# TensorE attention loop: pt_ready waits of the attention-times-V accumulation, and the place of the third transpose group

A Trainium2 kernel in raw Bass, reviewed for correctness before it was run.

## The reference

~~~python
import numpy as np
import jax
import jax.numpy as jnp
def _softmax(x, axis=-1):
    return jax.nn.softmax(x, axis=axis)
def _gelu(x):
    return jax.nn.gelu(x, approximate=True)
def _silu(x):
    return jax.nn.silu(x)
def _sigmoid(x):
    return jax.nn.sigmoid(x)
def _layernorm(x, axis=-1, eps=1e-05):
    m = jnp.mean(x, axis=axis, keepdims=True)
    v = jnp.var(x, axis=axis, keepdims=True)
    return (x - m) / jnp.sqrt(v + eps)
def _scatter_add(tgt, idx, src, axis=0):
    return tgt.at[idx].add(src)
def _segment_sum(src, seg, n):
    return jax.ops.segment_sum(src, seg, n)
kernel_name = 'mk_seq_postln_d1_jaxref_r8_41ce86'
def setup_inputs(seed: int=0):
    np.random.seed(seed)
    _w = jnp.asarray
    def _L0_attn_setup():
        import jax, jax.numpy as jnp
        import numpy as np
        HEADS = 16
        DIM_HEAD = 64
        B, T, C = (4, 256, 128)
        def apply_rope(x):
            d = x.shape[-1]
            seq_len = x.shape[1]
            inv_freq = 1.0 / 10000.0 ** (jnp.arange(0, d, 2, dtype=jnp.float32) / d)
            pos = jnp.arange(seq_len, dtype=jnp.float32)
            ang = pos[:, None] * inv_freq[None, :]
            sin = jnp.sin(ang)[None]
            cos = jnp.cos(ang)[None]
            x1, x2 = (x[..., 0::2], x[..., 1::2])
            rot = jnp.stack([x1 * cos - x2 * sin, x1 * sin + x2 * cos], axis=-1)
            return rot.reshape(x.shape)
        key = jax.random.key(seed)
        ks = jax.random.split(key, 6)
        inner = HEADS * DIM_HEAD
        w = 0.02
        return {'x': jax.random.normal(ks[0], (B, T, C), dtype=jnp.float32), 'Wq': jax.random.normal(ks[1], (C, inner), dtype=jnp.float32) * w, 'Wk': jax.random.normal(ks[2], (C, inner), dtype=jnp.float32) * w, 'Wv': jax.random.normal(ks[3], (C, inner), dtype=jnp.float32) * w, 'Wo': jax.random.normal(ks[4], (inner, C), dtype=jnp.float32) * w, 'bo': jnp.zeros((C,), dtype=jnp.float32)}
    _L0_attn_in = _L0_attn_setup()
    def _L0_ffn_setup():
        import jax, jax.numpy as jnp
        import numpy as np
        B, S, H, E, K, I = (4, 256, 128, 8, 2, 512)
        GATE_EPS = 1e-06
        LN_EPS = 1e-05
        key = jax.random.key(seed)
        k0, k1, k2, k3 = jax.random.split(key, 4)
        x = jax.random.normal(k0, (B, S, H), jnp.float32)
        gate_w = jax.random.normal(k1, (E, H), jnp.float32) * np.float32(np.sqrt(2.0 / (H + E)))
        expert_bias = jnp.zeros((E,), jnp.float32)
        w_up = jax.random.normal(k2, (E, I, H), jnp.float32) * np.float32(np.sqrt(2.0 / (H + I)))
        w_down = jax.random.normal(k3, (E, H, I), jnp.float32) * np.float32(np.sqrt(2.0 / (H + I)))
        return {'x': x, 'gate_w': gate_w, 'expert_bias': expert_bias, 'w_up': w_up, 'w_down': w_down}
    _L0_ffn_in = _L0_ffn_setup()
    _d = {'L0_attn_x': _L0_attn_in['x'], 'L0_attn_Wq': _L0_attn_in['Wq'], 'L0_attn_Wk': _L0_attn_in['Wk'], 'L0_attn_Wv': _L0_attn_in['Wv'], 'L0_attn_Wo': _L0_attn_in['Wo'], 'L0_attn_bo': _L0_attn_in['bo'], 'L0_ffn_gate_w': _L0_ffn_in['gate_w'], 'L0_ffn_expert_bias': _L0_ffn_in['expert_bias'], 'L0_ffn_w_up': _L0_ffn_in['w_up'], 'L0_ffn_w_down': _L0_ffn_in['w_down']}
    _x0 = _d['L0_attn_x']
    _d['L0_attn_x'] = jax.random.normal(jax.random.fold_in(jax.random.key(seed), 1), (8, 512, 128), dtype=_x0.dtype)
    del _x0
    return _d
def reference(L0_attn_x, L0_attn_Wq, L0_attn_Wk, L0_attn_Wv, L0_attn_Wo, L0_attn_bo, L0_ffn_gate_w, L0_ffn_expert_bias, L0_ffn_w_up, L0_ffn_w_down):
    def _L0_attn_ref(x, Wq, Wk, Wv, Wo, bo):
        import jax, jax.numpy as jnp
        import numpy as np
        HEADS = 16
        DIM_HEAD = 64
        B, T, C = (4, 256, 128)
        def apply_rope(x):
            d = x.shape[-1]
            seq_len = x.shape[1]
            inv_freq = 1.0 / 10000.0 ** (jnp.arange(0, d, 2, dtype=jnp.float32) / d)
            pos = jnp.arange(seq_len, dtype=jnp.float32)
            ang = pos[:, None] * inv_freq[None, :]
            sin = jnp.sin(ang)[None]
            cos = jnp.cos(ang)[None]
            x1, x2 = (x[..., 0::2], x[..., 1::2])
            rot = jnp.stack([x1 * cos - x2 * sin, x1 * sin + x2 * cos], axis=-1)
            return rot.reshape(x.shape)
        b, t, c = x.shape
        h, d = (HEADS, DIM_HEAD)
        scale = d ** (-0.5)
        def split_heads(z):
            return z.reshape(b, t, h, d).transpose(0, 2, 1, 3).reshape(b * h, t, d)
        q = split_heads(x @ Wq)
        k = split_heads(x @ Wk)
        v = split_heads(x @ Wv)
        q = apply_rope(q)
        k = apply_rope(k)
        sim = jnp.einsum('bid,bjd->bij', q, k) * scale
        causal = jnp.tril(jnp.ones((t, t), dtype=bool))
        sim = jnp.where(causal[None], sim, -jnp.inf)
        attn = jax.nn.softmax(sim, axis=-1)
        out = jnp.einsum('bij,bjd->bid', attn, v)
        out = out.reshape(b, h, t, d).transpose(0, 2, 1, 3).reshape(b, t, h * d)
        return out @ Wo + bo
    def _L0_ffn_ref(x, gate_w, expert_bias, w_up, w_down):
        import jax, jax.numpy as jnp
        import numpy as np
        B, S, H, E, K, I = (4, 256, 128, 8, 2, 512)
        GATE_EPS = 1e-06
        LN_EPS = 1e-05
        logits = jnp.einsum('bsh,eh->bse', x, gate_w) + expert_bias
        weights = jax.nn.softmax(logits, axis=-1)
        top_w, top_i = jax.lax.top_k(weights, K)
        top_w = top_w / (jnp.sum(top_w, axis=-1, keepdims=True) + GATE_EPS)
        sparse_w = jnp.sum(jax.nn.one_hot(top_i, E, dtype=weights.dtype) * top_w[..., None], axis=-2)
        out = jnp.zeros_like(x)
        for e in range(E):
            h = jax.nn.gelu(jnp.einsum('bsh,ih->bsi', x, w_up[e]), approximate=False)
            y = jnp.einsum('bsi,hi->bsh', h, w_down[e])
            out = out + sparse_w[..., e:e + 1] * y
        mu = jnp.mean(out, axis=-1, keepdims=True)
        var = jnp.mean(jnp.square(out - mu), axis=-1, keepdims=True)
        out = (out - mu) * jax.lax.rsqrt(var + LN_EPS)
        return out + x
    x = L0_attn_x
    x = _layernorm(x + _L0_attn_ref(x, L0_attn_Wq, L0_attn_Wk, L0_attn_Wv, L0_attn_Wo, L0_attn_bo), axis=-1)
    x = _layernorm(x + _L0_ffn_ref(x, L0_ffn_gate_w, L0_ffn_expert_bias, L0_ffn_w_up, L0_ffn_w_down), axis=-1)
    return x
_drawn_inputs = setup_inputs
def setup_inputs(seed=0):
    import zlib
    import numpy as np
    out = dict(_drawn_inputs(seed))
    spreads = {'L0_attn_bo': (0.0, 0.1), 'L0_ffn_expert_bias': (0.0, 0.1)}
    factors = {'L0_attn_Wq': 8.0, 'L0_attn_Wk': 8.0}
    for name, (base, spread) in spreads.items():
        noise = np.random.default_rng([zlib.crc32(name.encode()), seed]).standard_normal(out[name].shape)
        drawn = base * np.exp(spread * noise) if base else spread * noise
        out[name] = jnp.asarray(drawn.astype(out[name].dtype))
    for name, factor in factors.items():
        out[name] = (out[name] * factor).astype(out[name].dtype)
    return out
~~~

## The kernel before

This version passed the check below.

Parts that the change does not touch are left out, as marked.

~~~python
import concourse.bass as bass
from concourse import mybir
from contextlib import ExitStack
F32 = mybir.dt.float32
F32R = mybir.dt.float32r
ALU = mybir.AluOpType
ACT = mybir.ActivationFunctionType
AX = mybir.AxisListType
P = 128
B, T, C = 8, 512, 128
D = 64
HEADS = 16
PAIRS = HEADS // 2
E, I = 8, 512
QB = T // P
NT = B * QB
IB = I // P
UNITS = B * PAIRS
BLK = 2 * QB
ORDER = [(0, 3), (1, 3), (0, 2), (1, 2), (0, 0), (1, 0), (0, 1), (1, 1)]
GROUPS = [[3], [2, 0], [1]]
FIRST_OF = [0, 2, 6]
DONE_BY = [2, 6, 8]
VS = 4
VBLOCKS = B * PAIRS // VS * QB
K = 2
def tiles_begun(batches):
    return (batches * T * K + E * (P - 1)) // P
TILES = tiles_begun(B)
TABLE = TILES + -TILES % 4
REGION = B * T + P
SPARE = E * REGION
Y0 = 2 * E * P
SPARES = SPARE + (E - 1) * P
XT, GROUP = 20, 4
HEAD, FRONT = B // 4, B // 2
KNOWN = B - 2
EARLY = (FRONT * T * K - E * (P - 1)) // P
EARLY -= EARLY % GROUP
PARTS = ((0, QB // 2), (QB // 2, QB))
CLASSES = B - FRONT + 1 + len(PARTS)
AB_SEGMENTS, LATE_SEGMENTS = 2 * E, CLASSES * E
COMPLETE = [EARLY + E] * HEAD + [tiles_begun(max(FRONT, b + 1)) for b in range(HEAD, B - 1)]
PART_COMPLETE = [TILES - (QB - end) * K for first, end in PARTS]
DIRECT = 3
FIRST_DIRECT, LAST_ROWS = TILES - DIRECT, (PARTS[-1][1] - PARTS[-1][0]) * P
LAST_ROW = Y0 + (B * T - LAST_ROWS) * K
assert FIRST_DIRECT >= PART_COMPLETE[-2]
BIG = 2.0 ** 20
ROW = C + 2
LN_EPS = 1e-5
SEED, LOGITS_READ, SHIFTED, CHOSEN, RANKS_READ, SLOTS, ROUTE = 5, 6, 8, 19, 24, 32, 32
HIGH_AT, SPLIT_AT = 1, 4
STATS_AT, NORM_AT, TURN_AT, LOGITS_AT, PICK_AT, CHOOSE_AT, RANK_AT, PLACE_AT = 1, 2, 3, 4, 5, 6, 7, 0
HEAD_AT, FRONT_AT = (HEAD + 1) * PAIRS, (FRONT + 1) * PAIRS
SUMS_AT, REST_AT, NEXT_AT = FRONT_AT + 1, FRONT_AT + 2, FRONT_AT + PAIRS
EARLY_AT, TABLE_AT = FRONT_AT + 3, FRONT_AT + 5
BIAS_AT = 4
UP_AT = {58: (4,), 59: (5,), 60: (0, 1), 61: (2, 3), 62: (6, 7)}
POOL_SET = 11
MAGIC = 1.5 * 2.0 ** 23
STEPS_AT, STEPS_SET = 12, 4 + 2 * CLASSES + 1
COUNTED_HEAD, COUNTED_FRONT, COUNTED_EARLY, COUNTED_REST, COUNTED_NEXT = 8, 20, 31, 45, (52, 59)
I32 = mybir.dt.int32
BF16 = mybir.dt.bfloat16
LAST_TURN, LAST_LOGITS, LAST_EXP, LAST_RANK, LAST_TABLE, LAST_SENDS = 3, 4, 5, 7, 11, 7
LAST_COPY, LAST_PADS = 11, {21: (0, 1, 2, 3), 22: (4, 5), 23: (6, 7)}
LOAD_AT = {51: (0, 1), 58: (2, 3), 66: (4,)}
SUM_AT = {42: 0, 43: 1, 50: 2, 52: 3, 58: 4, 61: 5, 69: 6}
ADD_AT = {47: 0, 49: 1, 55: 2, 57: 3, 64: 4, 66: 5}
ROOTS_AT = {45: 0, 53: 1, 62: 2}
REFINE_AT = {46: 0, 54: 1, 63: 2}
FACTORS_AT = {54: (0, HEAD), 63: (HEAD, FRONT)}
MEET_AT, CLEAR_AT = 58, 20
NORM2_AT = {58 + i: (i // QB, i % QB, i % QB + 1) for i in range(HEAD * QB)}
NORM2_AT.update({67 + i: (HEAD, i, i + 1) for i in range(QB // 2)})
POOL_NORMS, LAST_NORMS = (0, 0, 0, 1, 1, 1, 0, 0), QB - PARTS[1][0]
AHEAD, XLEAD, W_LOADS = GROUP, 4, 18
EXPERTS_AT = {W_LOADS - AHEAD + 4 * i: (W_LOADS + 8 * i, min(W_LOADS + 8 * i + 8, TILES)) for i in range((TILES - W_LOADS + 7) // 8)}
EARLY_PLACES_AT = {50: (0, 8), 52: (8, 16), 54: (16, EARLY)}
EARLY_NUMBERS_AT = {51: (0, 8), 53: (8, 16), 55: (16, W_LOADS)}
PLACES_AT = {t: (t, min(t + 8, TILES)) for t in range(EARLY, TILES, 8)}
SPACE = 448
WARM = 9
GATE_EPS = 1e-6
ROOT_SEED = float(0x5F3759DF)
NEWTON = 3
NEG = -3.0e38
HUGE = 3.0e38
def build_block(nc, xT_h, x_h, wqk_h, wv_h, wo_h, bo_h, cos_h, sin_h, gate_h, ebias_h, wup_h, wdown_h, xrows, yrows, out_h):
    ctx = ExitStack()
    with ctx:
        def sb(name, shape, dtype=F32):
            return ctx.enter_context(nc.sbuf_tensor(name, shape, dtype))
        def ps(name, shape=(P, 512)):
            return ctx.enter_context(nc.psum_tensor(name, list(shape), F32))
        def sem(name):
            return ctx.enter_context(nc.semaphore(name))
# ... lines 99 to 125 left out
        V = [shared[:, i * QB * VS * P:(i + 1) * QB * VS * P].rearrange("p (b n) -> p b n", b=QB) for i in (1, 0)]
# ... lines 127 to 129 left out
        PT = [sb(f"PT{i}", [P, 2, QB, T]) for i in range(2)]
        OT = [sb(f"OT{i}", [P, T]) for i in range(2)]
# ... lines 132 to 185 left out
        ROOTS = [[(0, 0, HEAD)], [(0, HEAD, FRONT), (1, 0, HEAD)], [(0, FRONT, KNOWN), (1, HEAD, FRONT)],
# ... lines 187 to 191 left out
        def root_at(norm, batch):
            at = 0
            for part in ROOTS:
                for n, first, end in part:
                    if n == norm and first <= batch < end:
                        return at + QB * (batch - first)
                    at += QB * (end - first)
# ... lines 199 to 207 left out
        SB = [S_all[:, i, :] for i in range(4)]
        TB = ps("TB", (P, 2, 512))
        AO = ps("AO", (P, 2, 512))
        AB, OB = AO[:, 0, :], AO[:, 1, :]
        def v_bank(block):
            return [SB[3][:, :], TB[:, 1, :], AB[:, :], OB[:, :]][block]
        def q_bank(u):
            return AB if u == 0 else OB
        def k_bank(u):
            return SB[2] if u == 0 else TB[:, 0, :] if u == 1 else AB
        def o_bank(u):
            return SB[0] if u == UNITS - 2 else TB[:, 0, :]
        def y_bank(u):
            return (SB[2], SB[3]) if u == UNITS - 1 else (AB, OB)
        def wide(u):
            return S_all[:, 0:2, :] if u == UNITS - 1 else AO if u >= UNITS - 3 else TB
        XB, HB, FB = [AB[:, 0:P], TB[:, 1, 0:P]], SB[0:3], [OB[:, 0:C], TB[:, 0, 0:C]]
        consts_in, rope_in, w0_in = sem("consts_in"), sem("rope_in"), sem("w0_in")
# ... lines 226 to 243 left out
        transposed = sem("transposed")
        pt_ready = sem("pt_ready")
        pv_done = sem("pv_done")
        o_ready = sem("o_ready")
# ... lines 248 to 296 left out
        def wait(eng, semaphore, count):
            if not isinstance(count, int) or count > 0:
                eng.wait_ge(semaphore, count)
        def last_batch(batch):
# ... lines 301 to 304 left out
        def tiles(eng, emit, late=None):
            for t in range(TILES):
                if t == EARLY and late is not None:
                    late()
                emit(t, t % XT, t == 0, t == TILES - 1)
        def values(engine, table, at, n, limit):
            return nc.values_load_multi_w_load_instructions(table[0:1, bass.ds(at, n)], engines=[engine], min_val=0, max_val=limit)[1]
        def sent(b):
            return rows_sent[2] if b >= KNOWN else rows_sent[b % 2]
        def route_bank(b):
            return SB[3]
        def factors_of(b):
            return b // 2 + 1 if b < KNOWN else b - KNOWN + KNOWN // 2 + 1
        ZERO = LATE_SEGMENTS
        def lengths(i):
            return sums[0][:, ZERO + 1 + E * i:ZERO + 1 + E * i + E]
        def prefix(engine, done, n, dst):
            src = 0
            for k in (1, 2, 4, 8, 16, 32):
                if k < n:
                    out = dst[:, 0:n + 1] if 2 * k >= n else sums[1 - src][:, ZERO:ZERO + n + 1]
                    done(engine.tensor_tensor(out, sums[src][:, ZERO:ZERO + n + 1], sums[src][:, ZERO - k:ZERO + n + 1 - k], ALU.add))
                    src = 1 - src
        @block.sync
        def _(sp):
            def attention_loads(u, p, n, batch, first, last):
                if first:
# ... lines 332 to 338 left out
                    for dst, src in ((bo_t, bo_h), (gate_t, gate_h), (ebias_t, ebias_h)):
                        sp.dma_start(dst[:, :], src).then_inc(consts_in, 16)
                if n == 0 and not last_batch(batch):
                    wait(sp, x_high, batch)
                    wait(sp, x_split, batch)
# ... lines 344 to 348 left out
                if first:
                    load_x(0)
                if n == 2 and not last_batch(batch):
                    load_x(batch + 1)
                if 1 <= u < 1 + E:
# ... lines 354 to 357 left out
                if u in UP_AT:
# ... lines 359 to 367 left out
                    for e in UP_AT[u][1:]:
                        load_up(e)
                if n == TURN_AT and batch > 0:
                    copy_rows(batch - 1)
                if u == CLEAR_AT:
# ... lines 373 to 473 left out
        def _(pool):
# ... lines 475 to 607 left out
            def attention(u, p, n, batch, first, last):
                if u == STEPS_AT:
                    set_steps()
                if batch > 1 and n == PLACE_AT + 1:
                    rows_ready(batch - 2)
                if 1 < batch < B - 1 and n > PLACE_AT:
                    send_row(batch - 2, n - 1)
                if last_batch(batch) and PLACE_AT < n <= QB:
                    send_row(batch - 2, 2 * n - 2)
                    send_row(batch - 2, 2 * n - 1)
                if batch > 0 and n == NORM_AT:
                    norm_x1(batch - 1)
                if n == SPLIT_AT and not last_batch(batch):
                    split_x(batch, u)
                if u + 2 < UNITS:
                    rotate_k(u + 2, p)
                    rotate_q(u + 2, p)
                if 1 < batch < B - 1 and n == PAIRS - 1:
                    send_row(batch - 2, n)
                if u == HEAD_AT:
# ... lines 628 to 651 left out
            for choice, (step, count) in enumerate((
                    (maxed, BLK * u), (maxed, BLK * UNITS), (exped, BLK * UNITS), (pt_ready, 3 * u + 3), (pv_done, UNITS),
                    (y_done, UNITS), (y_read, 2 * UNITS), (xT_ready, 2))):
                pool.wait_ge(step, count)
# ... lines 656 to 666 left out
                if t < FIRST_DIRECT - 3:
                    space()
                if t == LAST_SENDS:
                    rows_ready(B - 1)
                    for choice in range(QB * K):
                        send_row(B - 1, choice)
                        space()
            spaces = [0]
            def space():
                wait(pool, spaced, spaces[0])
                nc.gpsimd.memset(k_rot[:, 0:SPACE], 0.0).then_inc(spaced, 1)
                spaces[0] += 1
            tiles(pool, send_y)
            def norm_last(b):
                pool.wait_ge(factors_ready, factors_of(b))
                for i in range(QB * b + QB - POOL_NORMS[b], QB * b + QB):
                    nc.gpsimd.tensor_scalar(f_acc[:, i, :], f_acc[:, i, :], mv2[:, 1, i, 0:1], root_of(1, i),
                                            ALU.subtract, ALU.mult).then_inc(last_normed, 1)
            for b in range(KNOWN):
                norm_last(b)
        @block.tensor
        def _(pe):
            def project(bank, n, which, batch):
                at = (n % 2) * 2 * P + which * P
                if isinstance(batch, int) and batch == 0:
                    return nc.tensor.matmul(bank[:, :], w_stage[n // 2][:, at:at + P], x_first[:, :], start=True, stop=True)
                high, low = (wqk[:, n // 2, i, at:at + P] for i in range(2))
                nc.tensor.matmul(bank[:, :], high, x_hi[batch % 2][:, :], start=True, stop=False)
                nc.tensor.matmul(bank[:, :], low, x_hi[batch % 2][:, :], start=False, stop=False)
                return nc.tensor.matmul(bank[:, :], high, x_lo[batch % 2][:, :], start=False, stop=True)
            def inputs_ready(n, batch):
                if isinstance(batch, int) and batch == 0:
                    pe.wait_ge(w0_in if n == 0 else wqk_in[n // 2], 16)
                    pe.wait_ge(x0_in, 16)
                elif n == 0:
                    pe.wait_ge(w_split, PAIRS // 2)
                    pe.wait_ge(x_split, batch)
            def project_q(u, n, batch):
                inputs_ready(n, batch)
                if u == 2:
                    pe.wait_ge(v_ready, QB)
                elif 2 < u <= VBLOCKS - QB + 2:
                    pe.wait_ge(v_ready, QB + u - 2)
                elif u > 2:
                    pe.wait_ge(y_read, 2 * (u - 3))
                project(q_bank(u), n, 0, batch).then_inc(q_proj, 1)
            def project_k(u, n, batch):
                inputs_ready(n, batch)
                if u == 2:
                    pe.wait_ge(v_ready, 3)
                elif u == 3:
                    pe.wait_ge(k_read, 3)
                elif u > 3:
                    pe.wait_ge(y_read, 2 * (u - 4) + 1)
                project(k_bank(u), n, 1, batch).then_inc(k_proj, 1)
            def project_v(block, bank=None):
                group, i = block // QB, block % QB
                tokens = slice(i * P, i * P + P)
                pairs = slice(group % 2 * VS * P, (group % 2 + 1) * VS * P)
                if bank is None:
                    bank = OB
                    u = block - QB + 1
                    if u == 1:
                        pe.wait_ge(q_read, 3)
                    else:
                        pe.wait_ge(y_read, 2 * (u - 1))
                if group < 3:
                    x = x_first
                    if block == 0:
                        pe.wait_ge(wv_in, 16)
                    if group == 2:
                        x = x_next
                        pe.wait_ge(x_next_in, 16)
                    last = nc.tensor.matmul(bank, x[:, tokens], wv[:, pairs], start=True, stop=True)
                else:
                    if i == 0:
                        pe.wait_ge(x_split, group // 2)
                        pe.wait_ge(wv_split, 2)
                    high, low = x_hi[group // 2 % 2][:, tokens], x_lo[group // 2 % 2][:, tokens]
                    nc.tensor.matmul(bank, high, wv_parts[:, 0, pairs], start=True, stop=False)
                    nc.tensor.matmul(bank, high, wv_parts[:, 1, pairs], start=False, stop=False)
                    last = nc.tensor.matmul(bank, low, wv_parts[:, 0, pairs], start=False, stop=True)
                last.then_inc(v_proj, 1)
            def score(u, p, group):
                for i, qb in enumerate(GROUPS[group]):
                    at = 3 * P * i
                    for h in range(2):
                        half = slice(D * h, D * h + D)
                        nc.tensor.matmul(SB[2 * (group % 2) + h][:, at:at + (qb + 1) * P], qT[p][half, qb * P:qb * P + P],
                                         kT[p][half, 0:(qb + 1) * P], start=True, stop=True).then_inc(scored, 1)
            def transpose(u, p, group):
                pe.wait_ge(exped, BLK * u + DONE_BY[group])
                if group == 0:
                    wait(pe, o_ready, min(u, UNITS - 2))
                    if u == 0:
                        pe.wait_ge(k_read, 2)
                elif group == 2:
                    pe.wait_ge(maxed, min(BLK * (u + 1) + DONE_BY[1], BLK * UNITS))
                elif u == UNITS - 1:
                    pe.wait_ge(o_ready, u)
                    pe.wait_ge(maxed, BLK * UNITS)
                elif wide(u) is TB:
                    pe.wait_ge(pt_ready, 3 * u + 1)
                else:
                    pe.wait_ge(y_read, 2 * u)
                    if u == UNITS - 2:
                        pe.wait_ge(tables_ready, 1)
                to = TB if group == 0 else wide(u)
                for i, qb in enumerate(GROUPS[group]):
                    for h in range(2):
                        j = ORDER.index((h, qb))
                        for kb in range(qb + 1):
                            if group == 2:
                                bank = SB[2][:, (2 * h + kb) * P:(2 * h + kb + 1) * P]
                            else:
                                bank = to[:, h, (3 * i + kb) * P:(3 * i + kb + 1) * P]
                            last = nc.tensor.transpose(bank, Pr[j][:, kb * P:kb * P + P], ident[:, :])
                last.then_inc(transposed, 1)
            def attend(u, p):
                pe.wait_ge(v_ready, QB * (u // VS + 1))
                pe.wait_ge(pt_ready, 3 * u + (1 if u == UNITS - 1 else 2))
                if u == UNITS - 2:
                    pe.wait_ge(maxed, BLK * UNITS)
                for kb in reversed(range(QB)):
                    if kb == 2 and u == UNITS - 1:
                        pe.wait_ge(pt_ready, 3 * u + 2)
                    if kb == 1:
                        pe.wait_ge(pt_ready, 3 * u + 3)
                    for h in range(2):
                        last = nc.tensor.matmul(o_bank(u)[D * h:D * h + D, kb * P:T], V[u // VS % 2][:, kb, u % VS * P + D * h:u % VS * P + D * h + D],
                                                PT[p][:, h, kb, kb * P:T], start=(kb == QB - 1), stop=(kb == 0),
                                                skip_group_check=True)
                last.then_inc(pv_done, 1)
            def project_out(u, p):
                pe.wait_ge(wo_in[p], 16 * (u // 2 + 1))
                pe.wait_ge(o_ready, u + 1)
                if u == UNITS - 1:
                    pe.wait_ge(pt_ready, 3 * UNITS)
                    pe.wait_ge(maxed, BLK * UNITS)
                    pe.wait_ge(routed, ROUTE * (B - 2) + RANKS_READ)
                else:
                    pe.wait_ge(k_read, min(u + 4, UNITS))
                    pe.wait_ge(q_read, min(u + 4, UNITS))
                    if wide(u - 1) is AO:
                        pe.wait_ge(pt_ready, 3 * (u - 1) + 2)
                for i in range(QB):
                    for h in range(2):
                        half = slice(D * h, D * h + D)
                        last = nc.tensor.matmul(y_bank(u)[h][:, i * P:i * P + P], OT[p][half, i * P:i * P + P],
                                                wo[p][half, :], start=True, stop=True)
                last.then_inc(y_done, 1)
            def bank_free(b, u):
                if b == B - 1:
                    pe.wait_ge(y_read, 2 * UNITS)
                else:
                    pe.wait_ge(maxed, BLK * u + DONE_BY[1])
            def transpose_x1(b, u):
                pe.wait_ge(x1_ready, (QB + 1) * (b + 1))
                bank_free(b, u)
                for i in range(QB):
                    last = nc.tensor.transpose(route_bank(b)[:, i * P:i * P + P], pay[b % 2][:, i, 0, 0:C], ident[:, :])
                last.then_inc(x1_tr, 1)
            def logits(b, u):
                pe.wait_ge(x1T_ready, b + 1)
                bank_free(b, u)
                for i in range(QB):
                    last = nc.tensor.matmul(route_bank(b)[:, i * E:i * E + E], x1T[:, i * P:i * P + P], gate_t[:, :],
                                            start=True, stop=True)
                last.then_inc(logits_done, 1)
            def rank(b, u):
                pe.wait_ge(routed, ROUTE * b + CHOSEN)
                bank_free(b, u)
                flat = cc[:, :, :].rearrange("p n e -> p (n e)")
                bank = route_bank(b)
                nc.tensor.matmul(bank[:, 0:QB * E], before_t[:, :], flat, start=True, stop=True)
                nc.tensor.matmul(bank[:, QB * E:2 * QB * E], ones_t[:, :], flat, start=True, stop=True).then_inc(ranked, 1)
            def warm_up():
                pe.wait_ge(zeros_set, 1)
                zeros = PT[0][:, 0, 0, 0:P]
                for i in range(WARM):
                    nc.tensor.matmul(SB[0][:, 0:P], zeros, zeros, start=True, stop=True)
            def attention(u, p, n, batch, first, last):
                if first:
                    warm_up()
                    project_q(0, 0, 0)
                    project_k(0, 0, 0)
                    project_q(1, 1, 0)
                    project_k(1, 1, 0)
                    for block in range(QB - 1):
                        if block == 2:
                            pe.wait_ge(q_read, 1)
                        project_v(block, v_bank(block))
                    pe.wait_ge(pool_set, POOL_SET)
                second = ((n + 2) % PAIRS, batch + 1 if n >= PAIRS - 2 else batch)
                pe.wait_ge(q_ready, u + 1)
                pe.wait_ge(k_ready, u + 1)
                wait(pe, maxed, BLK * u)
                score(u, p, 0)
                if u >= 2:
                    project_out(u - 2, p)
                    pe.wait_ge(pt_ready, 3 * (u - 1))
                elif first:
                    pe.wait_ge(q_read, 2)
                    project_v(QB - 1, v_bank(QB - 1))
                    pe.wait_ge(k_read, 1)
                    pe.wait_ge(v_ready, 1)
                if batch > 0 and n == TURN_AT + 1:
                    pe.wait_ge(x1T_ready, batch)
                if batch > 0 and n == LOGITS_AT + 1:
                    pe.wait_ge(routed, ROUTE * (batch - 1) + LOGITS_READ)
                if batch > 1 and n == 0:
                    pe.wait_ge(routed, ROUTE * (batch - 2) + RANKS_READ)
                if u == TABLE_AT + 1:
                    pe.wait_ge(tables_ready, 1)
                score(u, p, 1)
                pe.wait_ge(maxed, BLK * u + DONE_BY[0])
                score(u, p, 2)
                if not first:
                    transpose(u - 1, 1 - p, 0)
                if u + 2 < UNITS:
                    project_k(u + 2, *second)
                if 1 <= u <= VBLOCKS - QB:
                    project_v(QB + u - 1)
                if not first:
                    transpose(u - 1, 1 - p, 1)
                if batch > 0 and n == TURN_AT:
                    transpose_x1(batch - 1, u)
                if batch > 0 and n == LOGITS_AT:
                    logits(batch - 1, u)
                if batch > 0 and n == RANK_AT:
                    rank(batch - 1, u)
                if u == TABLE_AT:
                    turn_places(0, batch - 1, u)
                if u + 2 < UNITS:
                    project_q(u + 2, *second)
                if not first:
                    transpose(u - 1, 1 - p, 2)
                if not first:
                    attend(u - 1, 1 - p)
            def turn_places(n, b, u):
                pe.wait_ge(places_ready, n + 1)
                bank_free(b, u)
                nc.tensor.transpose(route_bank(b)[0:2, 0:P], places[:, :], ident[:, :]).then_inc(places_turned, 1)
            def transpose_x(t):
                pe.wait_ge(xt_in[t % XT], 16 * (t // XT + 1))
                nc.tensor.transpose(XB[t % 2], xt[t % XT][:, 0:C], ident[:, :]).then_inc(x_tr, 1)
            def up(t):
                if t < W_LOADS:
                    pe.wait_ge(w_tile_in[t % AHEAD], 16 * (t // AHEAD + 1))
                else:
                    pe.wait_ge(w_ready, t - W_LOADS + 1)
                pe.wait_ge(xT_ready, t + 1)
                for ib in range(IB):
                    last = nc.tensor.matmul(HB[t % 3][:, ib * P:ib * P + P], w_tile[t % AHEAD][:, ib * P:ib * P + P], xT[t % 4][:, :],
                                            start=True, stop=True)
                last.then_inc(up_done, 1)
            def down(t, e):
                pe.wait_ge(gelu_done, t + 1)
                if t == TILES - 1:
                    pe.wait_ge(direct_ready, 1)
                else:
                    wait(pe, y_ready, t - 1)
                for ib in range(IB):
                    last = nc.tensor.matmul(FB[t % 2], hT[t % 3][:, ib * P:ib * P + P],
                                            wdown[:, bass.ds(e * IB + ib, 1), :].rearrange("p a c -> p (a c)"),
                                            start=(ib == 0), stop=(ib == IB - 1))
                last.then_inc(down_done, 1)
            def expert(t):
                return pe.value_load(tile_expert[0:1, bass.ds(t, 1)], min_val=0, max_val=E - 1)
            attention_units(attention)
            u = UNITS - 1
            transpose(u, 1, 0)
            project_out(u - 1, 0)
            transpose(u, 1, 1)
            transpose(u, 1, 2)
            pe.wait_ge(y_read, 2 * u - 1)
            transpose_x(0)
            attend(u, 1)
            transpose_x(1)
            up(0)
            transpose_x(2)
            project_out(u, 1)
            def route_last(t):
                b = B - 1
                if t == LAST_TURN:
                    transpose_x1(b, None)
                if t == LAST_LOGITS:
                    logits(b, None)
                if t == LAST_RANK:
                    pe.wait_ge(routed, ROUTE * b + LOGITS_READ)
                    rank(b, None)
                if t == LAST_TABLE:
                    turn_places(1, b, None)
            def ffn(t, s, first, last):
                e = None if first else expert(t - 1)
                if t + 1 < TILES:
                    if t + 1 == 2:
                        pe.wait_ge(y_read, 2 * UNITS - 1)
                    up(t + 1)
                if t + 3 < TILES:
                    transpose_x(t + 3)
                if t == 1:
                    pe.wait_ge(w_in, 16 * 2 * E)
                    pe.wait_ge(y_read, 2 * UNITS - 2)
                if not first:
                    down(t - 1, e)
                route_last(t)
            def last_tables():
                pe.wait_ge(tables_ready, 2)
            tiles(pe, ffn, last_tables)
            down(TILES - 1, expert(TILES - 1))
            def add_direct(t):
                if t == TILES - 1:
                    pe.wait_ge(y_ready, TILES - 2)
                else:
                    pe.wait_ge(direct_ready, t - FIRST_DIRECT + 1)
                pe.wait_ge(met, t - FIRST_DIRECT + 1)
                for i in range(*PARTS[1]):
                    at = (i - PARTS[1][0]) * P
                    nc.tensor.matmul(SB[i][:, 0:C], meets[t - FIRST_DIRECT][:, at:at + P], ys[t % XT], start=(t == FIRST_DIRECT), stop=False)
            def add_choices(i, part):
                first = part == 0
                pe.wait_ge(y_last_in[part], 16)
                y = y_buf(B - 1)
                nc.tensor.matmul(SB[i][:, 0:C], ident[:, :], y[:, i, 0:C], start=first, stop=False)
                nc.tensor.matmul(SB[i][:, 0:C], ident[:, :], y[:, i, C:K * C], start=False, stop=True).then_inc(last_summed, 1)
            for t in range(FIRST_DIRECT, TILES):
                add_direct(t)
            for part in range(len(PARTS)):
                for i in range(*PARTS[part]):
                    add_choices(i, part)
        @block.scalar
        def _(act):
            nc.scalar.dma_start(w_stage[0][:, 0:2 * P], wqk_h[:, 0:2 * P]).then_inc(w0_in, 16)
            def copy_v(block, bank=None):
                group, i = block // QB, block % QB
                act.wait_ge(v_proj, block + 1)
                if i == 0:
                    wait(act, pv_done, VS * (group - 1))
                nc.scalar.activation(V[group % 2][:, i, :], OB if bank is None else bank, ACT.Copy).then_inc(v_ready, 1)
            def exp(u, p, j):
                g, (h, qb) = BLK * u + j, ORDER[j]
                group = [qb in members for members in GROUPS].index(True)
                act.wait_ge(maxed, g + 1)
                if j == FIRST_OF[group]:
                    wait(act, transposed, 3 * (u - 1) + group + 1)
                if j == 0:
                    wait(act, inverted, u - 1)
                n = (qb + 1) * P
                nc.scalar.activation(Pr[j][:, 0:n], Sm[j], ACT.Exp, bias=nmax[:, j:j + 1], scale=-1.0,
                                     accum_out=rsum[p][:, h * QB + qb:h * QB + qb + 1]).then_inc(exped, 1)
            def copy_pt(u, p, group):
                act.wait_ge(transposed, 3 * u + group + 1)
                if group == 0:
                    wait(act, pv_done, u - 1)
                for i, qb in enumerate(GROUPS[group]):
                    if group == 2:
                        source = SB[2][:, :].rearrange("k (h b q) -> k h b q", h=2, q=P)
                    else:
                        source = (wide(u) if group else TB)[:, :, 3 * P * i:(3 * i + qb + 1) * P].rearrange("k h (b q) -> k h b q", q=P)
                    last = nc.scalar.activation(PT[p][:, :, 0:qb + 1, qb * P:qb * P + P], source, ACT.Copy)
                last.then_inc(pt_ready, 1)
            def copy_o(u, p):
                act.wait_ge(pv_done, u + 1)
# ... lines 1031 to 1035 left out
            def attention(u, p, n, batch, first, last):
# ... lines 1037 to 1039 left out
                if u >= 2:
                    copy_o(u - 2, p)
                if not first:
                    for j in range(2, BLK):
                        exp(u - 1, 1 - p, j)
                if n == HIGH_AT and not last_batch(batch):
                    act.wait_ge(x_next_in, 16 * (batch + 1))
                    wait(act, q_proj, PAIRS * batch)
                    nc.scalar.activation(x_hi[(batch + 1) % 2][:, :], x_next[:, :], ACT.Copy).then_inc(x_high, 1)
                if batch > 0 and n == PICK_AT:
                    exp_logits(batch - 1)
                if not first:
                    copy_pt(u - 1, 1 - p, 0)
                if 1 <= u <= VBLOCKS - QB:
                    copy_v(QB + u - 1)
                if not first:
                    copy_pt(u - 1, 1 - p, 1)
                    copy_pt(u - 1, 1 - p, 2)
# ... lines 1058 to 1077 left out
            def ffn(t, s, first, last):
                if t == LAST_EXP + 1:
                    copy_xT(t + 3)
                if t + 1 < TILES:
                    gelu(t + 1)
                if t + 3 < TILES and t != LAST_EXP + 1:
                    copy_xT(t + 3)
                if not first and t - 1 < FIRST_DIRECT:
                    weight_y(t - 1)
                if t == TILES - 2:
# ... lines 1088 to 1147 left out
        def _(dve):
# ... lines 1149 to 1174 left out
            def mask_max(u, j):
                h, qb = ORDER[j]
                group = [qb in members for members in GROUPS].index(True)
                n, at = (qb + 1) * P, 3 * P * GROUPS[group].index(qb)
                dve.wait_ge(scored, BLK * u + (DONE_BY[group] if len(GROUPS[group]) > 1 else j + 1))
                wait(dve, exped, BLK * (u - 1) + j + 1)
                nc.vector.tensor_tensor_reduce(out=Sm[j], in0=SB[2 * (group % 2) + h][:, at:at + n], in1=causal[:, T - n:T],
# ... lines 1182 to 1369 left out
            def attention(u, p, n, batch, first, last):
# ... lines 1371 to 1387 left out
                if u == 1:
                    dve.wait_ge(consts_in, 16 * 3)
                    add_bias(0)
                if n == BIAS_AT and not last_batch(batch):
                    add_bias(batch + 1)
                if batch > 1 and n == PLACE_AT:
                    place_rows(batch - 2)
                if batch > 0:
# ... lines 1396 to 1420 left out
                if u + 2 < UNITS:
                    rope_k(u + 2)
                    if not first:
                        rope_q(u + 2)
                if not first:
                    invert(u - 1, 1 - p)
            def copy_last():
# ... lines 1428 to 1432 left out
                dve.wait_ge(pv_done, u - 1)
                nc.vector.tensor_copy(PT[1][:, :, :, T - P:T], TB[:, :, :].rearrange("k h (b q) -> k h b q", q=P)).then_inc(pt_ready, 1)
            attention_units(attention)
            copy_last()
# ... lines 1437 to 1629 left out
def rope_tables():
# ... lines 1631 to 1634 left out
    cos = np.tile(np.repeat(np.cos(ang), 2, axis=0), (2, 1))
    sin = np.tile((np.sin(ang)[:, None, :] * sign).reshape(D, T), (2, 1))
    return np.ascontiguousarray(cos, np.float32), np.ascontiguousarray(sin, np.float32)
def kernel(**inputs):
# ... lines 1639 to 1661 left out
    args = [nc.dram_tensor(k, v.shape, mybir.dt.from_np(v.dtype), kind="ExternalInput").ap() for k, v in arrays.items()]
    args.append(nc.dram_tensor("xrows", (SPARES + P, ROW), F32, kind="Internal").ap())
    args.append(nc.dram_tensor("yrows", (Y0 + B * T * K, C), F32, kind="Internal").ap())
    out = nc.dram_tensor("out_0", (B * T, C), F32, kind="ExternalOutput").ap()
# ... lines 1666 to 1669 left out
~~~

## The change

The change lets the attention-times-V accumulation begin as soon as the probabilities its first key block needs have been copied to PT. Key block 3 is only used by query block 3, which transpose group 0 delivers. So every unit now takes the staged waits (3u+1, 3u+2, 3u+3) that so far only the last unit used. The third transpose group is also issued ahead of the next query projection, so that ScalarE receives its last copy earlier and TensorE has projection work to cover that copy.

~~~diff
--- before.py
+++ after.py
@@ -783,13 +783,13 @@
                             last = nc.tensor.transpose(bank, Pr[j][:, kb * P:kb * P + P], ident[:, :])
                 last.then_inc(transposed, 1)
             def attend(u, p):
                 pe.wait_ge(v_ready, QB * (u // VS + 1))
-                pe.wait_ge(pt_ready, 3 * u + (1 if u == UNITS - 1 else 2))
+                pe.wait_ge(pt_ready, 3 * u + 1)
                 if u == UNITS - 2:
                     pe.wait_ge(maxed, BLK * UNITS)
                 for kb in reversed(range(QB)):
-                    if kb == 2 and u == UNITS - 1:
+                    if kb == 2:
                         pe.wait_ge(pt_ready, 3 * u + 2)
                     if kb == 1:
                         pe.wait_ge(pt_ready, 3 * u + 3)
                     for h in range(2):
@@ -896,12 +896,12 @@
                 if batch > 0 and n == RANK_AT:
                     rank(batch - 1, u)
                 if u == TABLE_AT:
                     turn_places(0, batch - 1, u)
+                if not first:
+                    transpose(u - 1, 1 - p, 2)
                 if u + 2 < UNITS:
                     project_q(u + 2, *second)
-                if not first:
-                    transpose(u - 1, 1 - p, 2)
                 if not first:
                     attend(u - 1, 1 - p)
             def turn_places(n, b, u):
                 pe.wait_ge(places_ready, n + 1)
~~~

## The check

The check is the build for the chip, then a run in the instruction-level simulator with its race detector on. The run must end, and the outputs must be finite and agree with the reference within bounds. The ways it can end:

A. it passes
B. a data race: two accesses to the same memory (SBUF, PSUM or DRAM) that nothing orders, a PSUM bank conflict among them
C. a semaphore race: a wait that different increments can meet, or an increment or clear that is not ordered with a wait and can change what the wait sees
D. deadlock or hang: instructions wait on each other for ever, whether the build finds the cycle, the simulator stops, or the run times out
E. NaN or inf turns up in an output or on the way
F. wrong values: finite, but they differ from the reference by more than the check allows
G. a read of memory that was never written or still holds another tile's data, or an access out of bounds
H. the build refuses the kernel: no space, an operand or instruction that the hardware rules do not allow, or a check of the builder such as low-precision accumulation
I. the chip stops the program with an error

## The review, before the run

**PT operands of `attend`.** `GROUPS = [[3], [2, 0], [1]]`, and `copy_pt` fills `PT[p][:, :, 0:qb + 1, qb * P:...]`.
- kb=3 reads columns 384:512, which is qb 3 and group 0, so 3u+1 is enough.
- kb=2 adds qb 2 from group 1, and 3u+2 is now waited there.
- kb=1 adds qb 1 from group 2, and 3u+3 is waited there. kb=0 adds qb 0 from group 1, already covered.

As input data the staged waits are right.

**PSUM output of `attend`.** This place deserves the least trust.
- `o_bank(u)` is `TB[:, 0, :]` except at u = 62.
- `wide(u)` is `TB` for u ≤ 60, so group 1 of those units is transposed into the same two banks.
- Group 1 puts qb 2 at columns 0:384. Its second member, qb 0 (i=1, kb=0), goes to `(3 * i + kb) * P` = 384:512 of each bank.
- `copy_pt(u, p, 1)` on ScalarE reads both ranges, the 384:512 piece in its second activation, and only then raises pt_ready to 3u+2.
- The kb=3 matmuls write `o_bank(u)[D * h:D * h + D, 384:512]` with start=True. Those are the bytes holding the h=0, qb=0 transpose.

The old wait for 3u+2 protected this read as well as the PT data. The old exception, `1 if u == UNITS - 1`, was valid because `wide(63)` is `S_all[:, 0:2, :]`. It is also valid for u = 61 and 62, where `wide` is `AO`. It is not valid for u = 0 to 60.

**Other ordering between that read and that write.** Take attention trip u' = u+1.
- `transpose(u, ., 1)` already waits pt_ready 3u+1 when `wide(u) is TB`, so the new first wait in `attend` adds nothing there.
- `transpose(u, ., 2)` waits exped 8u+8. ScalarE issues all those exps before `copy_pt(u, ., 0)`.
- It also waits maxed 8(u+1)+6. `mask_max(u+1, j)` waits only for scores and exped 8u+j+1, neither of which follows `copy_pt(u, ., 1)`.
- `project_q(u'+2)` waits v_ready QB+u' for u'+2 up to 62. That is `copy_v(QB+u'-1)`, which ScalarE issues between `copy_pt` 0 and `copy_pt` 1. It therefore proves group 0 was copied and says nothing about group 1.
- At u'+2 = 63 the wait is y_read 120, about the output of unit 60-1 and earlier. It does not concern this copy.
- `attend`'s v_ready count was reached on earlier trips.

Nothing orders the PE write after the ACT read. At u=0, PE can pass pt_ready ≥ 1 and write TB[0] columns 384:512 while ScalarE still owes the qb 0 read and pt_ready = 2. This is a WAR race on identical bytes. PE and ACT also touch one bank and quadrant at once, which the Trainium skill's PSUM page gives as a collision. If the write lands first, PT for head 0, query block 0 holds partial sums, so wrong values would follow. An ordering-based race detector should report it first. The projection between the transposes and `attend` may hide the overlap in time, but it is not a synchronisation.

**Accumulation bits.** start=True at kb=3 clears the bits of the whole bank but not the data. kb 2, 1 and 0 then overwrite new columns and accumulate on old ones. This is unchanged.

**The moved transpose.** Group 2 goes to SB[2], guarded by the maxed count for group 1 scores. `project_q` writes OB. The two banks are disjoint, so the swap is safe in itself.

**Deadlock.** maxed 8u'+6 needs scores already issued in the trip, and exps that do not need the later `q_proj`. `bank_free` already waits the same count ahead of `project_q` on routing trips. The hidden VectorE order is the only doubt, and it is small.

**Counts.** `transposed`, `pt_ready`, `pv_done` and `q_proj` keep their increments per trip. `transposed` keeps its group order.

**Build, shapes, uninitialised reads.** No operand, shape or allocation changes.

A 3%, B 89%, C 1%, D 2%, E 0.5%, F 3%, G 0.5%, H 0.5%, I 0.5%.

Forecast: B

## The result

The version failed with a data race.

~~~text
PsumBankConflict: PSUM bank conflict (core 0): Activation READ(TB) and the earlier PE WRITE(TB) both use PSUM bank 4, partitions 0-31, and nothing orders them: the earlier instruction is PE instruction #59 and engine Activation is only synchronized with PE instructions through #53. Two engines may not access one 2048-byte PSUM bank within the same 32-partition quadrant at the same time, reads included and whether or not their bytes overlap (here partitions 0-63 on PE and 0-127 on Activation): the bank is one single-ported RAM per partition and the hardware does not arbitrate. On trn2 the NEFF runs to completion and NRT reports TRAINIUM_NC_ERROR_TYPE_PSUM_COLLISION (NRT_EXEC_COMPLETED_WITH_ERR, code 1004), a colliding read can return corrupted data and a colliding Activation or DVE write is mostly dropped; measured for every pairing of a PE write, an Activation read or write and a DVE read or write in one block, clean across quadrants and across banks. Order the two with a semaphore wait, or put them on different banks. (neuron-cc's scheduler fences such pairs, in a pass concourse does not run; Tile serializes the accesses to each PSUM bank.)
Prior Instruction I-3708 :  PE Matmult wait:S[pt_ready]>=1 out=[dt.float32@TB_set+384:[[1024, 64], [1, 128]]] in=[dt.float32@PT0_set+1920:[[4096, 128], [1, 128]], dt.float32@shared_set+3584:[[7168, 128], [1, 64]]] start_tensor_calc=True stop_tensor_calc=False tile_size=(128, 64) tile_position=(0, 0) 
Current Instruction I-12573 : ACT Activation wait:S[transposed]>=2 out=[dt.float32@PT0_set+256:[[4096, 128], [2048, 2], [512, 3], [1, 128]]] in=[dt.float32@TB_set:[[1024, 128], [512, 2], [1, 384]], 0, 1, 0] func=ActivationFunctionType.Copy 
~~~

## The repair

A later version passed the same check. Against the failing version:

~~~diff
--- before.py
+++ after.py
@@ -778,23 +778,23 @@
                         for kb in range(qb + 1):
                             if group == 2:
                                 bank = SB[2][:, (2 * h + kb) * P:(2 * h + kb + 1) * P]
                             else:
                                 bank = to[:, h, (3 * i + kb) * P:(3 * i + kb + 1) * P]
                             last = nc.tensor.transpose(bank, Pr[j][:, kb * P:kb * P + P], ident[:, :])
                 last.then_inc(transposed, 1)
             def attend(u, p):
                 pe.wait_ge(v_ready, QB * (u // VS + 1))
-                pe.wait_ge(pt_ready, 3 * u + 1)
+                pe.wait_ge(pt_ready, 3 * u + (1 if u == UNITS - 1 else 2))
                 if u == UNITS - 2:
                     pe.wait_ge(maxed, BLK * UNITS)
                 for kb in reversed(range(QB)):
-                    if kb == 2:
+                    if kb == 2 and u == UNITS - 1:
                         pe.wait_ge(pt_ready, 3 * u + 2)
                     if kb == 1:
                         pe.wait_ge(pt_ready, 3 * u + 3)
                     for h in range(2):
                         last = nc.tensor.matmul(o_bank(u)[D * h:D * h + D, kb * P:T], V[u // VS % 2][:, kb, u % VS * P + D * h:u % VS * P + D * h + D],
                                                 PT[p][:, h, kb, kb * P:T], start=(kb == QB - 1), stop=(kb == 0),
                                                 skip_group_check=True)
                 last.then_inc(pv_done, 1)
             def project_out(u, p):
~~~

## Which parts matter

Each of these was run through the same check:

- only the part of the repair at lines 787 to 787 (from `pe.wait_ge(pt_ready, 3 * u + 1)`) of the failing version: passed the check
- only the part of the repair at lines 791 to 791 (from `if kb == 2:`) of the failing version: failed with a data race, as before

## Why

**The fault.** In the failing version the first pt_ready wait of every `attend` is `pe.wait_ge(pt_ready, 3 * u + 1)`. For u = 0 to 60 that count says no more of unit u than that `copy_pt(u, p, 0)` has finished. Key block 3 needs no more than that from PT. The old count, 3u+2, had a second duty: it also held TensorE back until ScalarE had finished reading group 1 out of TB.

For u = 0 to 60, `wide(u)` returns `TB`, so group 1 is transposed into both TB banks, and `copy_pt(u, p, 1)` reads them with two activations:
- qb 2 (i=0): columns 0:384.
- qb 0 (i=1): columns 384:512.

`o_bank(u)` is `TB[:, 0, :]`. The first matmuls of `attend`, at kb=3, write its columns 384:512.

**The reported pair.**
- The PE matmul waits `S[pt_ready]>=1`, so 3u+1 = 1 and u = 0. Its operand at `PT0_set+1920` is h=0, kb=3: 3·512 + 384 = 1920.
- The ACT activation waits `S[transposed]>=2`, so 3u+group+1 = 2, which is group 1 of unit 0. Its output at `PT0_set+256` with three blocks is qb 2, the first of the two activations. It reads `[1, 384]`, columns 0:384 of both banks.

The bytes of this pair are disjoint. The complaint is one bank and quadrant with no order between the engines, and the message says overlap of bytes is not needed.

**The instruction numbers.** Counting PE matmuls and transposes from the start, without separate waits:
- Warm-up 9, four projections, three V blocks: 16.
- Trip 0: score group 0 (2), V block (1), score groups 1 and 2 (6), `project_k(2)`, `project_q(2)`: 27.
- Trip 1: scores 8 (35), transpose group 0 with 8 (43), `project_k(3)` (44), `project_v(4)` (45), transpose group 1 with 8 (53).
- Then transpose group 2 with 4 (57), `project_q(3)` (58), and the first `attend` matmul: 59.

So #53 is the transpose that raises `transposed` to 2, the furthest point in TensorE's order that ScalarE had waited for, and #59 is the early write.

**Why nothing else orders them.** `project_q(3)` waits v_ready ≥ 5, which is `copy_v(4)`. ScalarE issues that copy just before `copy_pt(0, ., 1)`, so TensorE is released with the group 1 read still to come. `transpose(u, p, 2)` waits on exped and maxed counts, which do not depend on that copy in the lines printed.

Had the run gone on, the second activation, later in ScalarE's order, would have read columns that the kb=3 write had already replaced. The check stopped before that, so wrong values are not shown.

**The repair.** The part at line 787, restoring `3 * u + (1 if u == UNITS - 1 else 2)`, passed alone. The last activation of `copy_pt(u, p, 1)` carries the increment to 3u+2 and ScalarE runs in order, so both TB reads precede the write. This cures the fault.

The part at line 791 failed alone with a data race, as before. With line 787 restored, the kb=2 wait for 3u+2 merely repeats a count already met for every unit but the last; for u = 63 it is the staged wait that the first version also had. The moved `transpose(u - 1, 1 - p, 2)` stays in the passing version, so its place did not by itself cause the failure.

**Not settled.** For u = 61, `wide` is `AO`, and for u = 62 it is `AO` with output in `SB[0]`, so this hazard is absent there and 3u+1 may be enough. A wait of 3u+2 only where `wide(u) is TB` is not run.

## On a chip

Yes, it can do harm: the Trainium skill's "PSUM — Partial Sum Buffer" page says that a TensorE write and a ScalarE read in one bank and quadrant at the same time raise a collision error (status 1004), and that the colliding read can return wrong data. By the code, if the kb=3 write lands before the qb 0 copy, PT would also take partial sums without any collision in time. Whether chip timing brings the two together is not run.

## The review in hindsight

The forecast was right, and the deciding step was to ask what the old count protected besides its input: "The old wait for 3u+2 protected this read as well as the PT data." It then checked other waits that might order the two and found that `project_q`'s v_ready count ends just before `copy_pt` group 1, and it named u=0 with pt_ready ≥ 1, as in the message.

One difference of emphasis is real. The review built the case on identical bytes, through the qb 0 piece "in its second activation". The tool stopped at the first activation, which reads columns 0:384 and shares no byte with the write. The review's next remark, that PE and ACT touch "one bank and quadrant at once", is what was reported. That argument needs no column arithmetic.

The remark that the projection "may hide the overlap in time, but it is not a synchronisation" was rightly qualified: in the run the PE write came first, with #58, the projection, already issued.

## What to carry to other kernels

Before lowering a wait, list everything the old count guaranteed: the data it delivers, and also the source buffer whose reading it marks as finished. When a PSUM bank is reused, look for the last reader of the bank by any engine, not only of the same columns, because a PE write and a ScalarE read in one bank and quadrant conflict even at disjoint columns. An exception for one trip (here the last unit) may rest on a different bank choice for that trip, so check the bank functions before extending it to all trips.
